# A change to a kernel

A Trainium2 kernel in Tile for eight cores. Each change is traced through the code before it is run; then its result is given, and at the end why.

## The reference

~~~python
import numpy as np
import jax
import jax.numpy as jnp
def _softmax(x, axis=-1):
    return jax.nn.softmax(x, axis=axis)
def _gelu(x):
    return jax.nn.gelu(x, approximate=True)
def _silu(x):
    return jax.nn.silu(x)
def _sigmoid(x):
    return jax.nn.sigmoid(x)
def _layernorm(x, axis=-1, eps=1e-5):
    m = jnp.mean(x, axis=axis, keepdims=True)
    v = jnp.var(x, axis=axis, keepdims=True)
    return (x - m) / jnp.sqrt(v + eps)
def _scatter_add(tgt, idx, src, axis=0):
    return tgt.at[idx].add(src)
def _segment_sum(src, seg, n):
    return jax.ops.segment_sum(src, seg, n)
kernel_name = 'mk_conv_preact_d1_conv_nchw256_20b66c'
def setup_float32(seed: int = 0):
    np.random.seed(seed)
    _w = jnp.asarray
    def _rec_inputs():
        import jax
        import jax.numpy as jnp
        _gk = jax.random.key(0)
        x = -2.928e-05 + 0.1 * jax.random.normal(jax.random.fold_in(_gk, 1), (4, 256, 64, 64), jnp.float32)
        return x
    x = _rec_inputs()
    def _L0_conv_setup():
        import jax, jax.numpy as jnp
        import numpy as np
        B, C, H, W = (4, 256, 64, 64)
        CI = C // 2
        EPS = 1e-05
        key = jax.random.key(0)
        ks = jax.random.split(key, 3)
        return {'x': jax.random.normal(ks[0], (B, C, H, W), dtype=jnp.float32) * 0.1, 'g_w': jax.random.normal(ks[1], (CI, C), dtype=jnp.float32) * 0.05, 'g_b': jnp.zeros((CI,), dtype=jnp.float32), 'W_w': jax.random.normal(ks[2], (C, CI), dtype=jnp.float32) * 0.05, 'W_b': jnp.zeros((C,), dtype=jnp.float32), 'gamma': jnp.ones((C,), dtype=jnp.float32), 'beta': jnp.zeros((C,), dtype=jnp.float32)}
    _L0_conv_all = _L0_conv_setup()
    _L0_conv_in = {k: v for k, v in _L0_conv_all.items() if k in ('g_w', 'g_b', 'W_w', 'W_b', 'gamma', 'beta', )}
    del _L0_conv_all
    return {
        "x": x,
        "L0_conv_g_w": _L0_conv_in["g_w"],
        "L0_conv_g_b": _L0_conv_in["g_b"],
        "L0_conv_W_w": _L0_conv_in["W_w"],
        "L0_conv_W_b": _L0_conv_in["W_b"],
        "L0_conv_gamma": _L0_conv_in["gamma"],
        "L0_conv_beta": _L0_conv_in["beta"],
    }
def reference_float32(x, L0_conv_g_w, L0_conv_g_b, L0_conv_W_w, L0_conv_W_b, L0_conv_gamma, L0_conv_beta):
    import jax
    import jax.numpy as jnp
    def _L0_conv_ref(x, g_w, g_b, W_w, W_b, gamma, beta):
        import jax, jax.numpy as jnp
        import numpy as np
        B, C, H, W = (4, 256, 64, 64)
        CI = C // 2
        EPS = 1e-05
        b, c, h, w = x.shape
        n = h * w
        ci = g_w.shape[0]
        g_x = jnp.einsum('oc,bchw->bohw', g_w, x) + g_b[None, :, None, None]
        g_x = g_x.reshape(b, ci, n).transpose(0, 2, 1)
        theta = x.reshape(b, c, n).transpose(0, 2, 1)
        phi = x.reshape(b, c, n)
        f = jnp.einsum('bnc,bcm->bnm', theta, phi)
        attn = jax.nn.softmax(f, axis=-1)
        y = jnp.einsum('bnm,bmc->bnc', attn, g_x)
        y = y.transpose(0, 2, 1).reshape(b, ci, h, w)
        wy = jnp.einsum('oc,bchw->bohw', W_w, y) + W_b[None, :, None, None]
        mean = wy.mean(axis=(0, 2, 3))
        var = wy.var(axis=(0, 2, 3))
        wy = (wy - mean[None, :, None, None]) * jax.lax.rsqrt(var[None, :, None, None] + EPS)
        wy = wy * gamma[None, :, None, None] + beta[None, :, None, None]
        return wy + x
    def _gn(v, G=32, eps=1e-5):
        B_, C_, H_, W_ = v.shape
        g = v.reshape(B_, G, C_ // G, H_, W_)
        m = jnp.mean(g, axis=(2, 3, 4), keepdims=True)
        s = jnp.var(g, axis=(2, 3, 4), keepdims=True)
        return ((g - m) / jnp.sqrt(s + eps)).reshape(v.shape)
    def _ln_c(v, eps=1e-6):
        m = jnp.mean(v, axis=1, keepdims=True)
        s = jnp.var(v, axis=1, keepdims=True)
        return (v - m) / jnp.sqrt(s + eps)
    def _ln_t(v, eps=1e-5):
        m = jnp.mean(v, axis=-1, keepdims=True)
        s = jnp.var(v, axis=-1, keepdims=True)
        return (v - m) / jnp.sqrt(s + eps)
    def _to_tokens(v):
        B_, C_, H_, W_ = v.shape
        return v.reshape(B_, C_, H_ * W_).transpose(0, 2, 1)
    def _from_tokens(t, like):
        B_, C_, H_, W_ = like.shape
        return t.transpose(0, 2, 1).reshape(B_, C_, H_, W_)
    x = x + _L0_conv_ref(_gn(x), L0_conv_g_w, L0_conv_g_b, L0_conv_W_w, L0_conv_W_b, L0_conv_gamma, L0_conv_beta)
    return x
_drawn_inputs = setup_float32
def setup_float32(seed=0):
    import zlib
    import numpy as np
    out = dict(_drawn_inputs(seed))
    spreads = {'L0_conv_g_b': (0.0, 0.1),
     'L0_conv_W_b': (0.0, 0.1),
     'L0_conv_gamma': (1.0, 0.2),
     'L0_conv_beta': (0.0, 0.1)}
    factors = {}
    for name, (base, spread) in spreads.items():
        noise = np.random.default_rng([zlib.crc32(name.encode()), seed]).standard_normal(out[name].shape)
        drawn = base * np.exp(spread * noise) if base else spread * noise
        out[name] = jnp.asarray(drawn.astype(out[name].dtype))
    for name, factor in factors.items():
        out[name] = (out[name] * factor).astype(out[name].dtype)
    return out
def setup_inputs():
    return {k: jnp.asarray(v).astype(jnp.bfloat16) for k, v in setup_float32(0).items()}
def reference(**inputs):
    out = reference_float32(**{k: v.astype(jnp.float32) for k, v in inputs.items()})
    return jax.tree.map(lambda v: v.astype(jnp.bfloat16), out)
~~~

## The kernel

This version passes the check below.

~~~python
import numpy as np
import concourse.bass as bass
from concourse import mybir
from concourse.libnrt import get_dma_mask_from_physical, logical_to_physical_core_id, PhysicalAddress
F32 = mybir.dt.float32
BF = mybir.dt.bfloat16
AF = mybir.ActivationFunctionType
ALU = mybir.AluOpType
AX = mybir.AxisListType
PS = bass.MemoryType.PSUM
POOL = mybir.EngineType.Pool
NP = 4096
NTOT = 4 * NP
S_SH, T_SH, N_MID = 46.0, -34.0, 256.0
N_LO, N_HI = 156.0, 386.0
HALF = 0.5 + 2.0 ** -8
CROSS = {0: (4, 6), 1: (5, 7), 2: (4, 6), 3: (5, 7)}
def input_shard_spec():
    return {}
def kernel(tc, ins, outs):
    nc = tc.nc
    x, out = ins["x"], outs[0]
    xv = x.rearrange("b (h p) y w -> p b h (y w)", p=128)
    ov = out.rearrange("b (h p) y w -> p b h (y w)", p=128)
    with tc.tile_pool(name="keep", bufs=1) as kp, tc.tile_pool(name="wk", bufs=2) as wk, \
            tc.tile_pool(name="sm", bufs=4) as sm, \
            tc.tile_pool(name="pf", bufs=2, space=PS) as pf, \
            tc.tile_pool(name="pa", bufs=4, space=PS) as pa:
        def ftile():
            return pf.tile([128, 1024], F32, name="f", tag="f")
        def atile():
            return pa.tile([128, 512], F32, name="acc", tag="acc")
        pid = nc.partition_id()
        batch = pid // 2
        half = pid % 2
        nhalf = (pid + 1) % 2
        xs = kp.tile([128, 2, NP], BF, name="xs")
        chunks = [(0, 512), (512, 512), (1024, 512), (1536, 256), (1792, 256)]
        for c0, w in chunks:
            nc.sync.dma_start(out=xs[:, :, c0:c0 + w], in_=xv[:, bass.ds(batch, 1), :, bass.ds(half * 2048 + c0, w)])
        gwr = kp.tile([128, 256], BF, name="gwr")
        nc.sync.dma_start(out=gwr[:], in_=ins["L0_conv_g_w"][:, :])
        wwr = kp.tile([128, 2, 128], BF, name="wwr")
        nc.sync.dma_start(out=wwr[:], in_=ins["L0_conv_W_w"].rearrange("(h p) c -> p h c", p=128))
        gb2 = kp.tile([128, 2, 2], BF, name="gb2")
        nc.sync.dma_start(out=gb2[:, 0, :], in_=ins["L0_conv_gamma"].rearrange("(h p) -> p h", p=128))
        nc.sync.dma_start(out=gb2[:, 1, :], in_=ins["L0_conv_beta"].rearrange("(h p) -> p h", p=128))
        xr = kp.tile([128, 2, 2, NP], BF, name="xr")
        xr3k = kp.tile([128, 2048], BF, name="xr3k")
        cs = kp.tile([128, 2, 128], F32, name="cs")
        nc.gpsimd.memset(cs[:, 0], 0.0625)
        nc.gpsimd.memset(cs[:, 1], 1.0)
        cgv = cs[:, 0].rearrange("p (j i) -> p j i", i=8)
        nc.gpsimd.affine_select(cgv, cgv, pattern=[[-8, 16], [0, 8]], compare_op=ALU.is_ge, fill=0.0, base=0, channel_multiplier=1)
        nc.gpsimd.affine_select(cgv, cgv, pattern=[[8, 16], [0, 8]], compare_op=ALU.is_ge, fill=0.0, base=7, channel_multiplier=-1)
        cg = kp.tile([128, 128], BF, name="cg")
        nc.gpsimd.tensor_scalar(cg[:], cs[:, 0], 2.0, None, op0=ALU.mult)
        nc.gpsimd.affine_select(cs[:, 1], cs[:, 1], pattern=[[-1, 128]], compare_op=ALU.is_equal, fill=0.0, base=0, channel_multiplier=1)
        idb = kp.tile([128, 128], BF, name="idb")
        nc.gpsimd.tensor_copy(idb[:], cs[:, 1])
        mhalf = kp.tile([128, 128], BF, name="mhalf")
        nc.gpsimd.memset(mhalf[:], -HALF)
        eps = kp.tile([128, 1], F32, name="eps")
        nc.vector.memset(eps[:], 1e-5)
        oneb = kp.tile([128, 1], BF, name="oneb")
        nc.vector.memset(oneb[:], 1.0)
        mh = kp.tile([128, 8], F32, name="mh")
        nc.vector.memset(mh[:], -0.5)
        wbias = kp.tile([128, 1], F32, name="wbias")
        nc.vector.memset(wbias[:], T_SH - N_MID / 2)
        st = kp.tile([128, 5, 6], F32, name="st")
        sa = kp.tile([128, 6], F32, name="sa")
        nc.vector.memset(sa[:, 5:6], 1e-5)
        p1s = atile()
        warm = ftile()
        def keep_warm(n):
            for _ in range(n):
                nc.tensor.matmul(warm[:, 0:512], cg[:], xs[:, 1, 0:512], start=True, stop=True)
        mv = kp.tile([128, 2, 3], F32, name="mv")
        bm = kp.tile([128, 2], F32, name="bm")
        gwT = kp.tile([128, 2, 128], BF, name="gwT")
        WT = kp.tile([128, 2, 128], BF, name="WT")
        mvall = kp.tile([128, 8, 6], F32, name="mvall")
        nc.gpsimd.memset(mvall[:], 0.0)
        with tc.manual_schedule(engines={mybir.EngineType.PE}):
            for i, (c0, w) in enumerate(chunks):
                nc.vector.bn_stats(st[:, i, :], xs[:, 0, c0:c0 + w])
                junk = wk.tile([128, 512], BF, name="junk", tag="T", bufs=9)
                nc.scalar.activation(junk[:, :w], xs[:, 1, c0:c0 + w], AF.Square, scale=2048.0 ** -0.5, accum_out=sa[:, i:i + 1])
                for c in range(c0, c0 + w, 256):
                    nc.tensor.matmul(p1s[:, 0:256], cg[:], xs[:, 1, c:c + 256], start=(c == 0), stop=(c == 1792))
            junk = wk.tile([128, 512], BF, name="junk", tag="T", bufs=9)
            nc.scalar.activation(junk[:, 0:256], p1s[:, 0:256], AF.Identity, scale=1.0 / 2048, accum_out=mv[:, 1, 0:1])
            nc.vector.bn_aggr(bm[:], st[:].rearrange("p k s -> p (k s)"))
            nc.vector.tensor_reduce(mv[:, 1, 2:3], sa[:], axis=AX.X, op=ALU.add)
            nc.vector.tensor_copy(mv[:, 0, 0:1], bm[:, 0:1])
            nc.vector.tensor_scalar(bm[:, 1:2], bm[:, 1:2], 1e-5, None, op0=ALU.add)
            nc.vector.tensor_scalar(mv[:, :, 1], mv[:, :, 0], -1.0, None, op0=ALU.mult)
            mv_ins = nc.vector.scalar_tensor_tensor(mv[:, 0, 2:3], bm[:, 0:1], bm[:, 0:1], bm[:, 1:2], op0=ALU.mult, op1=ALU.add)
            with tc.issue_after(mv_ins.ins):
                nc.vector.memset(xs[:, 0, 2048::512], 0.0)
            for h in range(2):
                pt = atile()
                ptb = pt[:].bitcast(BF)
                nc.tensor.transpose(ptb[:, :128], gwr[:, h * 128:(h + 1) * 128], idb[:])
                nc.tensor.transpose(ptb[:, 128:256], wwr[:, h, :], idb[:])
                nc.scalar.copy(gwT[:, h, :], ptb[:, :128])
                nc.scalar.copy(WT[:, h, :], ptb[:, 128:256])
            keep_warm(6)
            with tc.collective(replica_groups=[list(range(8))], shared_outs=[mvall[:]], sems=1) as cc:
                cc.remote_dma_broadcast_einops(mvall[:], mv[:].rearrange("p h s -> p (h s)"), remote_sem=cc.sems[0], repeat="R p f -> S p R f")
                cc.wait_inc(cc.sems[0], 16, acquire=[mvall[:]], expected_ns=2000)
            pg = atile()
            for t in range(2):
                nc.tensor.matmul(pg[:, 0:6], cs[:, 0], mvall[:, bass.ds(batch * 2 + t, 1), :].rearrange("p b s -> p (b s)"), start=(t == 0), stop=(t == 1))
            keep_warm(6)
        ab = kp.tile([128, 2, 2], F32, name="ab")
        va = kp.tile([128, 2], F32, name="va")
        nms = kp.tile([128, 2, 2], F32, name="nms")
        nm = nms[:, :, 0]
        pgo = pg[:, 0:6].rearrange("p (h s) -> p h s", h=2)
        nc.vector.tensor_copy(nms[:], pgo[:, :, 1:3])
        for h in range(2):
            nc.vector.scalar_tensor_tensor(va[:, h:h + 1], pgo[:, h, 0:1], nm[:, h:h + 1], nms[:, h, 1:2], op0=ALU.mult, op1=ALU.add)
        nc.gpsimd.tensor_tensor(ab[:, 0, :], va[:], mh[:, 0:2], ALU.pow)
        ab_ins = nc.vector.tensor_tensor(ab[:, 1, :], nm, ab[:, 0, :], ALU.mult)
        for k, (c_even, c_odd) in enumerate(((2048, 512), (2560, 0), (3072, 1536), (3584, 1024))):
            tc.keep_in_program_order(nc.sync.dma_start(
                out=xs[:, :, 2048 + k * 512:2560 + k * 512],
                in_=xv[:, bass.ds(batch, 1), :, bass.ds(nhalf * (c_even - c_odd) + c_odd, 512)]))
        for h in range(2):
            tc.keep_in_program_order(nc.sync.dma_start(out=xr[:, 0, h, :], in_=xv[:, 1, h, :]))
        loads = [(1, h, 0) for h in range(2)]
        for h in range(2):
            tc.keep_in_program_order(nc.sync.dma_start(out=xr[:, 1, h, 2048:4096], in_=xv[:, 2, h, 2048:4096]))
        UP = kp.tile([128, 16384], BF, name="UP")
        u = UP[:, 0:8192].rearrange("p (h n) -> p h n", h=2)
        phr = UP[:, 8192:12288].bitcast(F32)
        nn = kp.tile([128, 16], F32, name="nn")
        wcol = kp.tile([128, 16], F32, name="wcol")
        gk = kp.tile([128, 32, 132], BF, name="gk")
        gkf = gk[:].rearrange("p k c -> p (k c)").bitcast(F32).rearrange("p (k c) -> p k c", c=66)
        rbv = gkf[:, :, 65]
        nc.gpsimd.memset(gk[:, 0:16, 129:130], 0.0)
        def prelude(g):
            u2 = xr[:, 1, :, :]
            if g == 0:
                for k in range(2):
                    sl = slice(k * 512, (k + 1) * 512)
                    for h in range(2):
                        nc.vector.tensor_scalar(u[:, h, sl], xs[:, h, sl], nm[:, h:h + 1], ab[:, 0, h:h + 1], op0=ALU.add, op1=ALU.mult)
                    for h in range(2):
                        if h == 0 and k == 1:
                            nc.vector.tensor_tensor(u2[:, h, sl], u[:, h, sl], u[:, h, sl], ALU.mult)
                        else:
                            nc.scalar.activation(u2[:, h, sl], xs[:, h, sl], AF.Square, scale=ab[:, 0, h:h + 1], bias=ab[:, 1, h:h + 1])
                return
            sl = slice(g * 1024, (g + 1) * 1024)
            for h in range(2):
                tc.keep_in_program_order(nc.gpsimd.tensor_scalar(u[:, h, sl], xs[:, h, sl], nm[:, h:h + 1], ab[:, 0, h:h + 1], op0=ALU.add, op1=ALU.mult))
            if g == 1:
                for h in range(2):
                    tc.keep_in_program_order(nc.gpsimd.tensor_tensor(u2[:, h, sl], u[:, h, sl], u[:, h, sl], ALU.mult))
                tc.keep_in_program_order(nc.gpsimd.tensor_tensor(u2[:, 0, sl], u2[:, 0, sl], u2[:, 1, sl], ALU.add))
        def halves(g):
            return (0, 1) if g == 0 else (0,)
        def norms(g, ks=(0, 8)):
            u2 = xr[:, 1, :, g * 1024:(g + 1) * 1024]
            pn = atile()
            for k in range(*ks):
                for h in halves(g):
                    nc.tensor.matmul(pn[:, k:k + 1], u2[:, h, k * 128:(k + 1) * 128], oneb[:], start=(h == 0), stop=(h == halves(g)[-1]))
            return slice(g * 8 + ks[0], g * 8 + ks[1]), pn[:, ks[0]:ks[1]]
        def biases(ts, pn):
            nc.vector.tensor_scalar(rbv[:, ts], pn, -HALF, S_SH, op0=ALU.mult, op1=ALU.add)
        def weights(ts, pn):
            nc.vector.tensor_scalar(nn[:, ts], pn, N_HI, None, op0=ALU.min)
            nc.scalar.activation(wcol[:, ts], nn[:, ts], AF.Exp, bias=wbias[:], scale=HALF)
        def shift(g, k):
            u2 = xr[:, 1, :, g * 1024:(g + 1) * 1024]
            f = atile()
            for h in halves(g):
                nc.tensor.matmul(f[:], mhalf[:], u2[:, h, k * 512:(k + 1) * 512], start=(h == 0), stop=(h == halves(g)[-1]))
            return f
        def copyshift(g, k, f):
            nc.scalar.copy(phr[:, g * 1024 + k * 512:g * 1024 + (k + 1) * 512], f[:])
        def values(t4):
            f = atile()
            for k in range(4):
                for h in range(2):
                    nc.tensor.matmul(f[:, k * 128:(k + 1) * 128], u[:, h, (t4 + k) * 128:(t4 + k + 1) * 128], gwT[:, h, :], start=(h == 0), stop=(h == 1))
            return f
        def weighted(t4, f):
            w = wcol[:, t4:t4 + 4].unsqueeze(2)
            nc.vector.tensor_tensor(gk[:, t4:t4 + 4, 0:128], f[:].rearrange("p (k c) -> p k c", k=4), w.broadcast_to([128, 4, 128]), ALU.mult)
            nc.vector.tensor_copy(gk[:, t4:t4 + 4, 128:129], w)
        for g in range(2):
            prelude(g)
        psend = kp.tile([128, 12, 129], F32, name="psend")
        PLACE = {4: 0, 5: 4, 6: 8, 7: 0}
        precv = kp.tile([128, 16, 129], F32, name="precv")
        yT = kp.tile([128, 4, 512], BF, name="yT")
        ws = kp.tile([128, 62], F32, name="ws")
        wsr = ws[:, 0:60].rearrange("p (h k s) -> p h k s", h=2, s=6)
        wsall = kp.tile([128, 8, 62], F32, name="wsall")
        T = {}
        def qkdiag(j, keys, low, hooks=None):
            e = wk.tile([128, 10, 128], BF, name="e", tag="e3" if j == 3 else "e", bufs=1 if j == 3 else 8)
            t = wk.tile([128, 10, 128], BF, name="T", bufs=9)
            base = (0, 4, 7, 9)
            for tt in range(2):
                f = ftile()
                fs = wk.tile([128, 2, 512], F32, name="fs", tag="fs")
                for i in range(2):
                    k0 = j * 512 + (tt * 2 + i) * 128
                    for h in range(2):
                        nc.tensor.matmul(f[:, i * 512 + (tt * 2 + i) * 128:(i + 1) * 512], u[:, h, k0:k0 + 128], u[:, h, k0:(j + 1) * 512],
                                         start=(h == 0), stop=(h == 1))
                if hooks is not None and tt == 0:
                    yield
                for i in range(2):
                    r = tt * 2 + i
                    k0, c0 = j * 512 + r * 128, r * 128
                    fr = f[:, i * 512 + c0:(i + 1) * 512]
                    nc.vector.tensor_tensor(fs[:, i, c0:], fr, phr[:, k0:(j + 1) * 512], ALU.add)
                    if hooks is not None and r in hooks:
                        hooks[r]()
                    nc.scalar.activation(e[:, base[r]:base[r] + 4 - r, :].rearrange("p c n -> p (c n)"), fs[:, i, c0:], AF.Exp, bias=rbv[:, j * 4 + r:j * 4 + r + 1])
                    keys.append((j * 4 + r, lambda q, r=r: e[:, base[r] + q - r, :], tuple(range(r, 4))))
                if tt == 1:
                    nc.sync.dma_start_transpose(out=t[:, 0:9], in_=e[:, 0:9].rearrange("p c n -> p (c n)"))
                yield
            for c in range(1, 4):
                low.append((j * 4 + c, lambda q, c=c: t[:, base[q] + c - q, :], tuple(range(c))))
        def qkb(j, b, keys):
            cj = slice(j * 512, (j + 1) * 512)
            e = wk.tile([128, 4, 512], BF, name="e", bufs=8)
            for tt in range(2):
                f = ftile()
                for i in range(2):
                    k0 = b * 512 + (tt * 2 + i) * 128
                    for h in range(2):
                        nc.tensor.matmul(f[:, i * 512:(i + 1) * 512], u[:, h, k0:k0 + 128], u[:, h, cj], start=(h == 0), stop=(h == 1))
                fs = wk.tile([128, 2, 512], F32, name="fs", tag="fs")
                nc.vector.tensor_tensor(fs[:], f[:].rearrange("p (i n) -> p i n", i=2),
                                        phr[:, cj].unsqueeze(1).broadcast_to([128, 2, 512]), ALU.add)
                for i in range(2):
                    kt = b * 4 + tt * 2 + i
                    nc.scalar.activation(e[:, tt * 2 + i, :], fs[:, i, :], AF.Exp, bias=rbv[:, kt:kt + 1])
                if tt == 0:
                    yield
            t = wk.tile([128, 4, 4, 128], BF, name="T", bufs=9)
            nc.sync.dma_start_transpose(out=t[:].rearrange("p q c r -> p (q c) r"), in_=e[:].rearrange("p t n -> p (t n)"))
            T[(j, b)] = t
            keys += [(b * 4 + t_, lambda q, e=e, t_=t_: e[:, t_, q * 128:(q + 1) * 128], (0, 1, 2, 3)) for t_ in range(4)]
            if (j, b) in ((0, 2), (0, 3)):
                lb, lh, lk = loads.pop(0)
                lsl = slice(lk * 2048, (lk + 1) * 2048)
                tc.keep_in_program_order(nc.sync.dma_start(out=xr[:, lb, lh, lsl], in_=xv[:, lb + 1, lh, lsl]))
            yield
        def mix(gen, *work):
            mm = [w for ws_ in work for w in ws_]
            for n in (len(mm) // 2, len(mm)):
                next(gen)
                while mm and n > 0:
                    mm.pop(0)()
                    n -= 1
            for w in mm:
                w()
            for _ in gen:
                pass
        def tkeys(j, only=None):
            keys = []
            for (a, b), t in T.items():
                if b == j and only in (None, a):
                    keys += [(a * 4 + c, lambda q, t=t, c=c: t[:, q, c, :], (0, 1, 2, 3)) for c in range(4)]
            return keys
        def av(keys, acc, first, last, qs=(0, 1, 2, 3)):
            mm = [(kt, q, lhs) for kt, lhs, kq in keys for q in kq if q in qs]
            calls = []
            for n, (kt, q, lhs) in enumerate(mm):
                start = first and all(m[1] // 2 != q // 2 for m in mm[:n])
                stop = last and all(m[1] // 2 != q // 2 for m in mm[n + 1:])
                calls.append(lambda kt=kt, q=q, lhs=lhs, start=start, stop=stop: nc.tensor.matmul(
                    acc[q // 2][:, (q % 2) * 256:(q % 2) * 256 + 129], lhs(q), gk[:, kt, :129], start=start, stop=stop))
            return calls
        def run(calls):
            for c in calls:
                c()
        def aview(a):
            return a[:].rearrange("p (q c) -> p q c", q=2)[:, :, 0:129]
        stat_no = [0]
        def clamp(q):
            nc.vector.tensor_scalar(precv[:, q, 128:129], precv[:, q, 128:129], 1e-37, None, op0=ALU.max)
        def reciprocals(j, n=4, q0=0):
            rd = sm.tile([128, 4, 1], F32, name="rd")
            tc.keep_in_program_order(nc.vector.reciprocal(rd[:, :n], precv[:, j * 4 + q0:j * 4 + q0 + n, 128:129]))
            return rd
        def divide(j, rd, n=4, q0=0, dve=0):
            z = precv[:, j * 4 + q0:j * 4 + q0 + n, :]
            y = wk.tile([128, 4, 128], BF, name="y", bufs=3)
            if dve:
                nc.vector.tensor_tensor(y[:, :dve], z[:, :dve, 0:128], rd[:, :dve].broadcast_to([128, dve, 128]), ALU.mult)
            for q in range(dve, n):
                nc.scalar.activation(y[:, q, :], z[:, q, 0:128], AF.Copy, scale=rd[:, q, :])
            return y
        def project(j, y, n=4, q0=0, tile=atile):
            f = tile()
            fb = f[:].bitcast(BF)
            for q in range(n):
                nc.tensor.transpose(fb[:, q * 128:(q + 1) * 128], y[:, q, :], idb[:])
            yt = yT[:, j, q0 * 128:(q0 + n) * 128]
            nc.scalar.copy(yt, fb[:, 0:n * 128])
        def products(j, n=4, q0=0):
            f = ftile() if n > 2 else atile()
            w = 512 if n > 2 else 256
            fh = [f[:, h * w:h * w + n * 128] for h in range(2)]
            for h in range(2):
                nc.tensor.matmul(fh[h], WT[:, h, :], yT[:, j, q0 * 128:(q0 + n) * 128], start=True, stop=True)
            stat_no[0] += 1
            return stat_no[0] - 1, fh
        def stats(p, hs=(0, 1)):
            for h in hs:
                nc.vector.bn_stats(wsr[:, h, p[0], :], p[1][h])
        yall = UP[:].rearrange("p (s r n) -> p s r n", s=4, r=8)
        def arms():
            for arm in tc.SwitchCoreId([POOL], n=128):
                log = arm.logical
                base = log - log % 8
                def to(r):
                    me = logical_to_physical_core_id(log, 0)
                    ph = logical_to_physical_core_id(base + r, 0)
                    pa_ = PhysicalAddress.from_phys(ph)
                    mask = 0xFFFF if ph == me else get_dma_mask_from_physical(me, ph)
                    return dict(pid=pa_.pnc, routing_id=pa_.rid, dma_engine_mask=mask)
                n0 = 0
                for r in range(8):
                    a_, b_ = logical_to_physical_core_id(base + r, 0), logical_to_physical_core_id(base, 0)
                    n0 += 16 if a_ == b_ else bin(get_dma_mask_from_physical(a_, b_)).count("1")
                yield log % 8, to, n0
        PEO = mybir.EngineType.PE
        yp = kp.tile([128, 12, 129], F32, name="yp")
        def new():
            return [atile(), atile()]
        def send(j, acc):
            for i in range(2):
                last = nc.vector.tensor_copy(psend[:, PLACE[j] + 2 * i:PLACE[j] + 2 * i + 2, :], aview(acc[i]))
            return last
        def keep(j, acc):
            for i in range(2):
                nc.scalar.copy(yp[:, j * 4 + 2 * i:j * 4 + 2 * i + 2, :], aview(acc[i]))
        def add(j, acc):
            for i in range(2):
                q = slice(j * 4 + 2 * i, j * 4 + 2 * i + 2)
                nc.vector.tensor_tensor(yp[:, q, :], aview(acc[i]), yp[:, q, :], ALU.add)
        def merge(j):
            q = slice(j * 4, j * 4 + 4)
            nc.vector.tensor_tensor(precv[:, q, :], precv[:, q, :], yp[:, q, :], ALU.add)
        K = {(j, b): [] for j in range(4) for b in list(range(j, 4)) + list(CROSS[j])}
        L = {j: [] for j in range(4)}
        def blk(j, b):
            return qkdiag(j, K[j, j], L[j]) if b == j else qkb(j, b, K[j, b])
        def exchange(c0):
            with tc.collective(replica_groups=[list(range(8))], shared_outs=[precv[:, c0 * 4:c0 * 4 + 8]], sems=1, alternate_barrier_sems=True) as cc:
                (r_ex,) = cc.sems
                for rank, to, n0 in arms():
                    for i in range(2):
                        d, q = (c0 + (i ^ (rank % 2))) * 4, PLACE[4 + c0 + i]
                        cc.remote_dma(precv[:, d:d + 4, :], psend[:, q:q + 4, :], remote_sem=r_ex, **to(rank ^ 1))
                    cc.wait_inc(r_ex, 32, acquire=[precv[:, c0 * 4:c0 * 4 + 8]], expected_ns=3500)
        with tc.manual_schedule(engines={PEO, mybir.EngineType.DVE, mybir.EngineType.Activation}):
            g00 = qkdiag(0, K[0, 0], L[0], hooks={1: lambda: weights(*pn0)})
            next(g00)
            sh0 = shift(0, 0)
            pn0 = norms(0, (0, 4))
            nc.vector.tensor_copy(phr[:, 0:256], sh0[:, 0:256])
            nc.scalar.copy(phr[:, 256:512], sh0[:, 256:512])
            biases(*pn0)
            for _ in g00:
                pass
            pn1 = norms(0, (4, 8))
            biases(*pn1)
            weights(*pn1)
            weighted(0, values(0))
            g01 = blk(0, 1)
            sh1 = shift(0, 1)
            copyshift(0, 1, sh1)
            next(g01)
            next(g01)
            weighted(4, values(4))
            acc0 = new()
            mix(blk(1, 1), av(K[0, 0], acc0, True, False))
        with tc.manual_schedule(engines={PEO}):
            gbf = kp.tile([128, 2, 2], F32, name="gbf")
            tc.keep_in_program_order(nc.gpsimd.tensor_copy(gbf[:], gb2[:]))
            pn2 = norms(1)
            biases(*pn2)
            weights(*pn2)
            for k in range(2):
                copyshift(1, k, shift(1, k))
            mix(blk(0, 2), av(K[0, 1], acc0, False, False))
            for t4 in (8, 12):
                weighted(t4, values(t4))
            nc.vector.tensor_reduce(ws[:, 60:61], rbv[:, 0:16], axis=AX.X, op=ALU.min)
            nc.vector.tensor_reduce(ws[:, 61:62], rbv[:, 0:16], axis=AX.X, op=ALU.max)
            mix(blk(0, 3), av(L[0], acc0, False, False))
            for g in (2, 3):
                prelude(g)
            with tc.collective(replica_groups=[list(range(8))], shared_outs=[gk[:, 16:32]], sems=1, alternate_barrier_sems=True) as cc:
                (r_g,) = cc.sems
                for rank, to, n0 in arms():
                    for i in range(4):
                        d = 16 + 4 * (i ^ (1 - rank % 2))
                        cc.remote_dma(gkf[:, d:d + 4, :], gkf[:, 4 * i:4 * i + 4, :], remote_sem=r_g, **to(rank ^ 1))
                    cc.wait_inc(r_g, 64, acquire=[gk[:, 16:32]], expected_ns=3500)
            mix(blk(1, 2), av(K[0, 2], acc0, False, False))
            mix(blk(1, 3), av(K[0, 3], acc0, False, True))
            keep(0, acc0)
            pga = atile()
            for t in range(2):
                nc.tensor.matmul(pga[:, 0:24].rearrange("p (b s) -> p b s", s=6), cs[:, 0], mvall[:].rearrange("p (b t) s -> p b t s", t=2)[:, :, t, :],
                                 start=(t == 0), stop=(t == 1))
            gst = kp.tile([128, 4, 2, 3], F32, name="gst")
            aball = kp.tile([128, 4, 4], F32, name="aball")
            A1 = kp.tile([128, 4, 2], F32, name="A1")
            B1 = kp.tile([128, 4, 2], F32, name="B1")
            nc.scalar.copy(gst[:].rearrange("p b h s -> p (b h s)"), pga[:, 0:24])
            nc.vector.tensor_tensor(A1[:], gst[:, :, :, 0], gst[:, :, :, 1], ALU.mult)
            nc.vector.tensor_tensor(A1[:], A1[:], gst[:, :, :, 2], ALU.add)
            nc.gpsimd.tensor_tensor(aball[:, :, 0:2], A1[:], mh[:].rearrange("p (b h) -> p b h", h=2), ALU.pow)
            nc.vector.tensor_tensor(aball[:, :, 2:4], gst[:, :, :, 1], aball[:, :, 0:2], ALU.mult)
            nc.vector.tensor_tensor(B1[:], aball[:, :, 2:4], gbf[:, 1, :].unsqueeze(1).broadcast_to([128, 4, 2]), ALU.add)
            nc.gpsimd.tensor_scalar(A1[:], aball[:, :, 0:2], 1.0, None, op0=ALU.add)
            tiles = [(b, gg, h) for g0 in range(2) for b in range(4) for gg in (g0, g0 + 2) for h in range(2)]
            raw3 = [UP[:, 12288:14336], UP[:, 14336:16384], xr3k[:]]
            xr3 = [None, None, xr3k[:]]
            def res(b, gg, h):
                sl = slice(gg * 1024, (gg + 1) * 1024)
                if b == 3:
                    return xr3[2 * h + gg // 2][:, gg % 2 * 1024:gg % 2 * 1024 + 1024]
                return xs[:, h, sl] if b == 0 else xr[:, b - 1, h, sl]
            def residual1(b, gg, h):
                r = x_ = res(b, gg, h)
                if b == 3:
                    x_ = raw3[2 * h + gg // 2][:, gg % 2 * 1024:gg % 2 * 1024 + 1024]
                return nc.gpsimd.tensor_scalar(r, x_, A1[:, b, h:h + 1], B1[:, b, h:h + 1], op0=ALU.mult, op1=ALU.add)
            def residual(b, ks=range(4)):
                for _, gg, h in [t for t in tiles if t[0] == b and 2 * t[2] + t[1] // 2 in ks]:
                    tc.keep_in_program_order(residual1(b, gg, h))
            acc1 = new()
            mix(blk(2, 2), av(K[1, 1], acc1, True, False), av(tkeys(1, 0), acc1, False, False))
            mix(blk(2, 3), av(K[1, 2], acc1, False, False), av(L[1], acc1, False, False))
            residual(0)
            for i in range(3):
                tc.keep_in_program_order(nc.sync.dma_start(out=raw3[i], in_=xv[:, 3, i // 2, i % 2 * 2048:i % 2 * 2048 + 2048]))
            mix(blk(3, 3), av(K[1, 3], acc1, False, True))
            keep(1, acc1)
            acc2 = new()
            mix(blk(0, 4), av(K[2, 2], acc2, True, False), av(L[2], acc2, False, False))
            mix(blk(2, 4), av(K[2, 3], acc2, False, False), av(tkeys(2, 0), acc2, False, False))
            residual(1)
            mix(blk(1, 5), av(tkeys(2, 1), acc2, False, True))
            keep(2, acc2)
            acc4 = new()
            mix(blk(3, 5), av(tkeys(4, 0), acc4, True, False))
            residual(2)
            residual(3, (2,))
            mix(blk(0, 6), av(tkeys(4, 2), acc4, False, True))
            send(4, acc4)
            acc5 = new()
            mix(blk(2, 6), av(tkeys(5, 1), acc5, True, False))
            mix(blk(1, 7), av(tkeys(5, 3), acc5, False, True))
            send(5, acc5)
        exchange(0)
        with tc.manual_schedule(engines={PEO}):
            accb = new()
            mix(blk(3, 7), av(K[0, 4], accb, True, False), av(K[0, 6], accb, False, True))
            add(0, accb)
            acc6 = new()
            run(av(tkeys(6, 0), acc6, True, False))
            run(av(tkeys(6, 2), acc6, False, True))
            send(6, acc6)
            raw3.append(wk.tile([128, 2048], BF, name="xr3", tag="e", bufs=8))
            tc.keep_in_program_order(nc.sync.dma_start(out=raw3[3][:], in_=xv[:, 3, 1, 2048:4096]))
            xr3.append(raw3[3])
            for i in range(2):
                xr3[i] = wk.tile([128, 2048], BF, name="xr3", tag="fs")
            residual(3, (0, 1))
        tc.keep_in_program_order(nc.gpsimd.memset(wsall[:], 0.0))
        with tc.manual_schedule(engines={PEO}):
            sdum = sm.tile([128, 1], F32, name="sdum")
            nc.scalar.activation(sdum[:], K[3, 7][3][1](3)[:, 0:1], AF.Sqrt)
            acc1 = new()
            run(av(K[1, 5], acc1, True, False))
            run(av(K[1, 7], acc1, False, True))
            add(1, acc1)
            clamp(slice(0, 8))
            merge(0)
            rd0 = reciprocals(0)
            y0 = divide(0, rd0, dve=4)
            merge(1)
            rd1 = reciprocals(1)
            y1 = divide(1, rd1)
            accb = new()
            run(av(K[2, 4], accb, True, False))
            run(av(K[2, 6], accb, False, True))
            add(2, accb)
            acc7 = new()
            run(av(tkeys(7, 1), acc7, True, False))
            acc3 = new()
            own3 = [K[3, 3], tkeys(3, 0), tkeys(3, 1), tkeys(3, 2), L[3], K[3, 5], K[3, 7]]
            c01 = [c for i, k in enumerate(own3) for c in av(k, acc3, i == 0, i == 6, qs=(0, 1))]
            c23 = [c for i, k in enumerate(own3) for c in av(k, acc3, i == 0, i == 6, qs=(2, 3))]
            run(c01[:24])
            run(av(tkeys(7, 3), acc7, False, True))
            send(7, acc7)
            project(0, y0, tile=ftile)
            run(c01[24:36])
            p0 = products(0)
            project(1, y1)
            stats(p0)
            run(c01[36:])
            p1_ = products(1)
        exchange(2)
        residual(3, (3,))
        with tc.manual_schedule(engines={PEO, mybir.EngineType.DVE, mybir.EngineType.Activation}):
            def total(q0, part):
                q = slice(q0, q0 + part.shape[1])
                nc.vector.tensor_tensor(precv[:, q, :], part, precv[:, q, :], ALU.add)
            clamp(slice(8, 16))
            merge(2)
            rd2 = reciprocals(2)
            y2 = divide(2, rd2, dve=4)
            total(12, aview(acc3[0]))
            rd3a = reciprocals(3, 2, 0)
            stats(p1_)
            run(c23[:26])
            project(2, y2)
            y3a = divide(3, rd3a, 2, 0)
            run(c23[26:40])
            p2 = products(2)
            stats(p2, (0,))
            run(c23[40:])
            project(3, y3a, 2, 0)
            total(14, aview(acc3[1]))
            rd3b = reciprocals(3, 2, 2)
            p3a = products(3, 2, 0)
            y3b = divide(3, rd3b, 2, 2, dve=1)
            project(3, y3b, 2, 2)
            stats(p2, (1,))
            stats(p3a)
            stats(products(3, 2, 2))
            warm = ftile()
            keep_warm(8)
        with tc.collective(replica_groups=[list(range(8))], shared_outs=[UP[:], wsall[:]], sems=3, alternate_barrier_sems=True) as cc:
            r_a, r_y, r_m = cc.sems
            for rank, to, n0 in arms():
                for j in range(4):
                    if j == 3:
                        cc.remote_dma(wsall[:, rank, :], ws[:], remote_sem=r_m, **to(0))
                    cc.remote_dma(yall[:, j, rank, :], yT[:, j, :], remote_sem=r_y if j > 1 else r_a, **to(0))
                if rank == 0:
                    cc.wait_inc(r_a, 2 * n0, acquire=[UP[:, 0:8192]], expected_ns=1000)
                    cc.wait_inc(r_m, n0, acquire=[wsall[:]], expected_ns=1500)
                    cc.wait_inc(r_y, 2 * n0, acquire=[UP[:, 8192:16384]], expected_ns=3000)
        SRC = {0: (0, 0), 1: (0, 1), 2: (1, 0), 3: (1, 1)}
        KIND = "HDHCBPBCPBCBPBCBPBCBPBCBPBCBCBCB"
        with tc.If(pid == 0):
            mw = kp.tile([128, 2, 2], F32, name="mw")
            sd = kp.tile([128, 2], F32, name="sd")
            sc = kp.tile([128, 2], F32, name="sc")
            dg = gwr[:].rearrange("p (h c) -> p h c", h=2)
            tb = kp.tile([128, 2], F32, name="tb")
            Ws = kp.tile([128, 2, 128], BF, name="Ws")
            ok = kp.tile([128, 3], F32, name="ok")
            okb = kp.tile([128, 1], BF, name="okb")
            oki = kp.tile([1, 1], mybir.dt.int32, name="oki")
            def coefficients():
                nc.scalar.activation(sd[:], mw[:, :, 1], AF.Sqrt, bias=eps[:])
                nc.vector.scalar_tensor_tensor(tb[:], mw[:, :, 0], -1.0, gbf[:, 0, :], op0=ALU.mult, op1=ALU.mult)
                nc.vector.reciprocal(sd[:], sd[:])
                nc.vector.tensor_tensor(sc[:], sd[:], gbf[:, 0, :], ALU.mult)
                nc.vector.tensor_tensor(tb[:], sd[:], tb[:], ALU.mult)
                for h in range(2):
                    nc.vector.tensor_scalar(dg[:, h, :], idb[:], sc[:, h:h + 1], None, op0=ALU.mult)
                p1 = atile()
                for h in range(2):
                    nc.tensor.matmul(p1[:, h * 128:(h + 1) * 128], wwr[:, h, :], dg[:, h, :], start=True, stop=True)
                return p1
            def scaled(p1):
                nc.scalar.copy(Ws[:], p1[:, 0:256].rearrange("p (h c) -> p h c", h=2))
            with tc.manual_schedule(engines={PEO, mybir.EngineType.DVE, mybir.EngineType.Activation, mybir.EngineType.Pool, mybir.EngineType.SP}):
                for h in range(2):
                    nc.vector.bn_aggr(mw[:, h, :], wsall[:, :, h * 30:(h + 1) * 30])
                first = []
                for b, gg, h in tiles[:3]:
                    f = ftile() if len(first) < 2 else None
                    fk = [f[:, 0:512], f[:, 512:1024]] if f is not None else [atile()[:], atile()[:]]
                    for k in range(2):
                        nc.tensor.matmul(fk[k], WT[:, h, :], yall[:, SRC[gg][1] * 2 + k, 2 * b + SRC[gg][0], :], start=True, stop=True)
                    first.append(fk)
                warm = atile()
                keep_warm(5)
                p1 = coefficients()
                os = {}
                def half(n, k, act):
                    b, gg, h = tiles[n]
                    if n not in os:
                        os[n] = wk.tile([128, 1024], BF, name="o", tag="T", bufs=9)
                    o = os[n][:, k * 512:(k + 1) * 512]
                    if act:
                        nc.scalar.activation(o, first[n][k], AF.Identity, bias=tb[:, h:h + 1], scale=sc[:, h:h + 1])
                    else:
                        nc.vector.tensor_scalar(o, first[n][k], sc[:, h:h + 1], tb[:, h:h + 1], op0=ALU.mult, op1=ALU.add)
                def addhalf(n, k, eng):
                    b, gg, h = tiles[n]
                    o = os[n][:, k * 512:(k + 1) * 512]
                    eng.tensor_tensor(o, o, res(b, gg, h)[:, k * 512:(k + 1) * 512], ALU.add)
                    nc.sync.dma_start(out=ov[:, b, h, gg * 1024 + k * 512:gg * 1024 + (k + 1) * 512], in_=o)
                half(0, 0, True)
                half(1, 0, False)
                addhalf(1, 0, nc.vector)
                addhalf(0, 0, nc.gpsimd)
                half(0, 1, True)
                scaled(p1)
                half(1, 1, False)
                half(2, 0, True)
                addhalf(0, 1, nc.vector)
                addhalf(1, 1, nc.vector)
                addhalf(2, 0, nc.vector)
                half(2, 1, True)
                addhalf(2, 1, nc.vector)
                late, stores, fs_ = [], [], {}
                def product(n):
                    b, gg, h = tiles[n]
                    rr, part = SRC[gg]
                    r = res(b, gg, h)
                    ys = [yall[:, part * 2 + k, 2 * b + rr, :] for k in range(2)]
                    if KIND[n] == "B":
                        fs_[n] = [atile()[:] for k in range(2)]
                        for k in range(2):
                            nc.tensor.matmul(fs_[n][k], Ws[:, h, :], ys[k], start=True, stop=True)
                        return
                    f = ftile()
                    for k in range(2):
                        k5 = slice(k * 512, (k + 1) * 512)
                        if KIND[n] == "C":
                            nc.tensor.matmul(f[:, k5], idb[:], r[:, k5], start=True, stop=False)
                        nc.tensor.matmul(f[:, k5], (Ws if KIND[n] == "C" else WT)[:, h, :], ys[k], start=(KIND[n] != "C"), stop=True)
                    fs_[n] = f[:]
                def flush(n):
                    for d in [d for d in late if d[0] <= n]:
                        d[1]()
                        late.remove(d)
                    for d in sorted(stores, key=lambda t: t[0]):
                        if d[0] <= n:
                            nc.sync.dma_start(out=d[1], in_=d[2])
                            stores.remove(d)
                for n, (b, gg, h) in enumerate(tiles):
                    if n < 3:
                        continue
                    r = res(b, gg, h)
                    o = wk.tile([128, 1024], BF, name="o", tag="T", bufs=9)
                    kind = KIND[n]
                    dst = ov[:, b, h, gg * 1024:(gg + 1) * 1024]
                    if n == 16:
                        nc.vector.tensor_reduce(ok[:, 0:1], wsall[:, :, 60], axis=AX.X, op=ALU.min)
                        nc.vector.tensor_reduce(ok[:, 1:2], wsall[:, :, 61], axis=AX.X, op=ALU.max)
                        nc.gpsimd.tensor_scalar(ok[:, 0:1], ok[:, 0:1], S_SH - HALF * N_HI, None, op0=ALU.is_ge)
                        nc.gpsimd.tensor_scalar(ok[:, 1:2], ok[:, 1:2], S_SH - HALF * N_LO, None, op0=ALU.is_le)
                        nc.gpsimd.tensor_tensor(okb[:], ok[:, 0:1], ok[:, 1:2], ALU.mult)
                    if kind != "B" and 3 < n < 31 and KIND[n + 1] == "B":
                        product(n + 1)
                    if n not in fs_:
                        product(n)
                    f = fs_.pop(n)
                    if kind == "B":
                        for k in range(2):
                            k5 = slice(k * 512, (k + 1) * 512)
                            nc.vector.scalar_tensor_tensor(o[:, k5], f[k], tb[:, h:h + 1], r[:, k5], op0=ALU.add, op1=ALU.add)
                            if n in (4, 6, 31):
                                nc.sync.dma_start(out=dst[:, k5], in_=o[:, k5])
                        if n in (4, 6):
                            continue
                    else:
                        nc.scalar.activation(o[:], f, AF.Identity, bias=tb[:, h:h + 1], scale=1.0 if kind == "C" else sc[:, h:h + 1])
                        if kind == "P":
                            nc.gpsimd.tensor_tensor(o[:], o[:], r, ALU.add)
                        elif kind == "A":
                            late.append((n + 1, lambda o=o, r=r: nc.vector.tensor_tensor(o[:], o[:], r, ALU.add)))
                    if n < 31:
                        stores.append((n + {"P": 5, "A": 1}.get(kind, 0), dst, o[:]))
                    flush(n if n < 30 else 99)
                pk = atile()
                nc.tensor.matmul(pk[0:1, 0:1], okb[:], oneb[:], start=True, stop=True)
                nc.scalar.copy(oki[:], pk[0:1, 0:1])
            n_ok = nc.values_load(oki[0:1, 0:1], min_val=0, max_val=128)
            with tc.If(n_ok < 128):
                xf, uf = xs, xr[:, 0]
                yf = UP[:].rearrange("p (b n) -> p b n", b=4)
                nc.vector.memset(gk[:, :, 128:129], 1.0)
                for b in range(4):
                    nc.sync.dma_start(out=xf[:], in_=xv[:, b])
                    for h in range(2):
                        nc.vector.tensor_scalar(uf[:, h, :], xf[:, h, :], aball[:, b, h:h + 1], aball[:, b, 2 + h:3 + h], op0=ALU.mult, op1=ALU.add)
                    for t in range(32):
                        f = atile()
                        for h in range(2):
                            nc.tensor.matmul(f[:, 0:128], uf[:, h, t * 128:(t + 1) * 128], gwT[:, h, :], start=(h == 0), stop=(h == 1))
                        nc.vector.tensor_copy(gk[:, t, 0:128], f[:, 0:128])
                    with tc.For_i(0, 32, 1) as i:
                        uq = [uf[:, h, bass.ds(i * 128, 128)] for h in range(2)]
                        mx = sm.tile([128, 9], F32, name="mx", bufs=2)
                        for c in range(8):
                            f = ftile()
                            for h in range(2):
                                nc.tensor.matmul(f[:, 0:512], uq[h], uf[:, h, c * 512:(c + 1) * 512], start=(h == 0), stop=(h == 1))
                            nc.vector.tensor_reduce(mx[:, c:c + 1], f[:, 0:512], axis=AX.X, op=ALU.max)
                        nc.vector.tensor_reduce(mx[:, 8:9], mx[:, 0:8], axis=AX.X, op=ALU.max)
                        nc.vector.tensor_scalar(mx[:, 8:9], mx[:, 8:9], -1.0, None, op0=ALU.mult)
                        ya = atile()
                        for c in range(8):
                            f = ftile()
                            for h in range(2):
                                nc.tensor.matmul(f[:, 0:512], uq[h], uf[:, h, c * 512:(c + 1) * 512], start=(h == 0), stop=(h == 1))
                            e = wk.tile([128, 2, 512], BF, name="ef", tag="T", bufs=9)
                            nc.scalar.activation(e[:, 0, :], f[:, 0:512], AF.Exp, bias=mx[:, 8:9])
                            pt = atile()
                            for t in range(4):
                                nc.tensor.transpose(pt[:].bitcast(BF)[:, t * 128:(t + 1) * 128], e[:, 0, t * 128:(t + 1) * 128], idb[:])
                            nc.vector.tensor_copy(e[:, 1, :], pt[:].bitcast(BF)[:, 0:512])
                            for t in range(4):
                                nc.tensor.matmul(ya[:, 0:129], e[:, 1, t * 128:(t + 1) * 128], gk[:, c * 4 + t, 0:129], start=(c + t == 0), stop=(c == 7 and t == 3))
                        rd = sm.tile([128, 4, 1], F32, name="rd")
                        nc.vector.reciprocal(rd[:, 0], ya[:, 128:129])
                        y = wk.tile([128, 4, 128], BF, name="y", bufs=3)
                        nc.vector.tensor_scalar(y[:, 0], ya[:, 0:128], rd[:, 0], None, op0=ALU.mult)
                        pt = atile()
                        nc.tensor.transpose(pt[:].bitcast(BF)[:, 0:128], y[:, 0], idb[:])
                        nc.vector.tensor_copy(yf[:, b, bass.ds(i * 128, 128)], pt[:].bitcast(BF)[:, 0:128])
                sf = wk.tile([128, 2, 32, 6], F32, name="sf", bufs=1)
                for c in range(32):
                    f = ftile()
                    for h in range(2):
                        nc.tensor.matmul(f[:, h * 512:(h + 1) * 512], WT[:, h, :], yf[:, c // 8, (c % 8) * 512:(c % 8 + 1) * 512], start=True, stop=True)
                        nc.vector.bn_stats(sf[:, h, c, :], f[:, h * 512:(h + 1) * 512])
                for h in range(2):
                    nc.vector.bn_aggr(mw[:, h, :], sf[:, h].rearrange("p c s -> p (c s)"))
                scaled(coefficients())
                for b in range(4):
                    nc.sync.dma_start(out=xf[:], in_=xv[:, b])
                    for gg in range(4):
                        for h in range(2):
                            sl = slice(gg * 1024, (gg + 1) * 1024)
                            nc.vector.tensor_scalar(xf[:, h, sl], xf[:, h, sl], A1[:, b, h:h + 1], B1[:, b, h:h + 1], op0=ALU.mult, op1=ALU.add)
                            o = wk.tile([128, 1024], BF, name="o", tag="T", bufs=9)
                            for k in range(2):
                                k5 = slice(gg * 1024 + k * 512, gg * 1024 + (k + 1) * 512)
                                f = atile()
                                nc.tensor.matmul(f[:], Ws[:, h, :], yf[:, b, k5], start=True, stop=True)
                                nc.vector.scalar_tensor_tensor(o[:, k * 512:(k + 1) * 512], f[:], tb[:, h:h + 1], xf[:, h, k5], op0=ALU.add, op1=ALU.add)
                            nc.sync.dma_start(out=ov[:, b, h, sl], in_=o[:])
~~~

## The check

Each version is built for the chip and then run in the instruction-level simulator with its race detector on. The run must end, and the outputs must be finite and agree with the reference within bounds. A version can fail by a data race, a semaphore race, a deadlock, NaN or inf, wrong values, a read of memory that it has not written, or a refusal by the build. The simulator fills memory that was never written with NaN and refuses most reads of bytes that still belong to an earlier tile. Tile gives a tile its slot at its first write; tiles of one tag take their slots in the order in which the code first writes them, while other ready work may be reordered; a deadlock over slots is found when the kernel is built.

## Change 1, to the kernel above

~~~diff
--- before.py
+++ after.py
@@ -204,7 +204,7 @@
         wsr = ws[:, 0:60].rearrange("p (h k s) -> p h k s", h=2, s=6)
         wsall = kp.tile([128, 8, 62], F32, name="wsall")
         T = {}
-        def qkdiag(j, keys, low, hooks=None):
+        def qkdiag(j, keys, low, early=False):
             e = wk.tile([128, 10, 128], BF, name="e", tag="e3" if j == 3 else "e", bufs=1 if j == 3 else 8)
             t = wk.tile([128, 10, 128], BF, name="T", bufs=9)
             base = (0, 4, 7, 9)
@@ -216,15 +216,13 @@
                     for h in range(2):
                         nc.tensor.matmul(f[:, i * 512 + (tt * 2 + i) * 128:(i + 1) * 512], u[:, h, k0:k0 + 128], u[:, h, k0:(j + 1) * 512],
                                          start=(h == 0), stop=(h == 1))
-                if hooks is not None and tt == 0:
+                if early and tt == 0:
                     yield
                 for i in range(2):
                     r = tt * 2 + i
                     k0, c0 = j * 512 + r * 128, r * 128
                     fr = f[:, i * 512 + c0:(i + 1) * 512]
                     nc.vector.tensor_tensor(fs[:, i, c0:], fr, phr[:, k0:(j + 1) * 512], ALU.add)
-                    if hooks is not None and r in hooks:
-                        hooks[r]()
                     nc.scalar.activation(e[:, base[r]:base[r] + 4 - r, :].rearrange("p c n -> p (c n)"), fs[:, i, c0:], AF.Exp, bias=rbv[:, j * 4 + r:j * 4 + r + 1])
                     keys.append((j * 4 + r, lambda q, r=r: e[:, base[r] + q - r, :], tuple(range(r, 4))))
                 if tt == 1:
@@ -369,13 +367,13 @@
                         cc.remote_dma(precv[:, d:d + 4, :], psend[:, q:q + 4, :], remote_sem=r_ex, **to(rank ^ 1))
                     cc.wait_inc(r_ex, 32, acquire=[precv[:, c0 * 4:c0 * 4 + 8]], expected_ns=3500)
         with tc.manual_schedule(engines={PEO, mybir.EngineType.DVE, mybir.EngineType.Activation}):
-            g00 = qkdiag(0, K[0, 0], L[0], hooks={1: lambda: weights(*pn0)})
+            g00 = qkdiag(0, K[0, 0], L[0], early=True)
             next(g00)
             sh0 = shift(0, 0)
             pn0 = norms(0, (0, 4))
-            nc.vector.tensor_copy(phr[:, 0:256], sh0[:, 0:256])
-            nc.scalar.copy(phr[:, 256:512], sh0[:, 256:512])
+            copyshift(0, 0, sh0)
             biases(*pn0)
+            weights(*pn0)
             for _ in g00:
                 pass
             pn1 = norms(0, (4, 8))
@@ -396,14 +394,14 @@
             pn2 = norms(1)
             biases(*pn2)
             weights(*pn2)
-            for k in range(2):
-                copyshift(1, k, shift(1, k))
             mix(blk(0, 2), av(K[0, 1], acc0, False, False))
             for t4 in (8, 12):
                 weighted(t4, values(t4))
             nc.vector.tensor_reduce(ws[:, 60:61], rbv[:, 0:16], axis=AX.X, op=ALU.min)
             nc.vector.tensor_reduce(ws[:, 61:62], rbv[:, 0:16], axis=AX.X, op=ALU.max)
             mix(blk(0, 3), av(L[0], acc0, False, False))
+            for k in range(2):
+                copyshift(1, k, shift(1, k))
             for g in (2, 3):
                 prelude(g)
             with tc.collective(replica_groups=[list(range(8))], shared_outs=[gk[:, 16:32]], sems=1, alternate_barrier_sems=True) as cc:
~~~

### Trace

1. The hunks in order:
- `qkdiag` signature: `hooks=None` becomes `early=False`; no buffer.
- `qkdiag` body: the first `yield` is keyed on `early`, and the call `hooks[r]()` between the `fs` add and the Exp goes.
- Opening block: `g00` takes `early=True`. The split copy of `sh0` into `phr[:, 0:512]` (DVE and ACT halves) becomes `copyshift(0, 0, sh0)` on ACT. `weights(*pn0)` follows `biases(*pn0)` directly (`nn`, `wcol`, columns 0:4).
- PE-scheduled block: the `copyshift(1, k, shift(1, k))` pair moves from before `mix(blk(0, 2), ...)` to after `mix(blk(0, 3), ...)`. It touches `phr[:, 1024:2048]`, `xr[:, 1, 0, 1024:2048]` and tag `acc`.

2. Generator control. Previously only `g00` passed `hooks`, so only it had the extra yield; now only it passes `early=True`. `next(g00)` stops after the four matmuls of tt=0, and the `for` drains the rest. Other callers see two yields as before. No `hooks` name survives in the body. Closed.

3. Can the opening block's fixed DVE and ACT orders lock? ACT: copy `sh0` to `phr[:, 0:512]`, Exp for `wcol[:, 0:4]`, Exp r=0, and on. DVE: `rbv` from `pn0`, `nn` min, `fs` adds. The ACT copy needs only PE's shift. The `wcol` Exp needs the `nn` min, which sits ahead of every `fs` add. The first add needs the ACT copy. Each wait points to earlier work, so no cycle forms. `copyshift(0, 0)` writes columns 0 to 511, the same bytes as the two old copies, and `f[:]` is an fp32 PSUM tile that ACT may read. `values(0)` uses `wcol[:, 0:4]` later, after the Exp. Closed.

4. PSUM slots at the moved call: tag `acc` has 4 buffers. `acc0` holds two, and each `shift(1, k)` takes one, freed by its ACT copy. Nothing else in this stretch holds an `acc` tile open, since `values(8)` and `values(12)` were consumed by `weighted`. No lock.

5. Is `phr[:, 1024:2048]` needed before its new write? `blk(0, 2)` and `blk(0, 3)` have j=0 and read `phr[:, 0:512]`; `blk(1, 2)` and `blk(1, 3)` read 512:1024. `blk(2, 2)` is the first reader of 1024:1536, and it comes later. Written in time.

6. Does the source of `shift(1, k)` still hold u² sums at its new place? It reads `u2 = xr[:, 1, :, g * 1024:(g + 1) * 1024]` with g=1 and `halves(1) = (0,)`, hence `xr[:, 1, 0, 1024:2048]`. `prelude(1)` filled this with u² summed over the halves. But `loads = [(1, h, 0) for h in range(2)]`, and at the end of `qkb` for (0, 2) the first entry is popped: lb=1, lh=0, lk=0, so `dma_start(out=xr[:, 1, 0, 0:2048], in_=xv[:, 2, 0, 0:2048])`. That covers exactly 1024:2048. The (0, 3) load covers half 1, which `shift(1, k)` does not read.

7. The order is fixed by the trace: `norms(1)` reads u2, the DMA overwrites it (Tile orders that write-after-read), then `shift(1, 0)` and `shift(1, 1)` read what the DMA wrote. Tile places a wait on the DMA, so this is no race and no unwritten read. The bytes are batch 2's raw x, spread about 0.1.

8. Size of the effect. Correct `phr` is about -0.504·|u_q|², near -129 for |u|²≈256. Now it is -0.504 times a sum of 128 values of spread 0.1, i.e. a magnitude around 0.6. In `qkdiag(2, ...)`, a diagonal entry gives Exp of |u|² + 0 - 0.504·|u|² + 46, about 127 + 46 = 173. Even at the norm floor of 156 it is about 123. fp32 and bf16 overflow above about 88.7, so `e` becomes inf on every diagonal of chunks 2 and 3.

9. Could the fallback hide it? `ok` comes from `ws[:, 60:62]`, the min and max of `rbv[:, 0:16]`, which `biases` still computes from the correct norms. The fallback stays off. The inf entries enter the numerator and the column 128 sum of `acc2` and `acc3`; reciprocal gives 0 and inf·0 gives NaN in `y`, then in `yT`, the statistics and `out`.

10. Weighing: the reordered opening block and slots hold. The overwritten u2 is met on every schedule, and its first visible sign is Exp overflow in `blk(2, 2)`, ahead of any comparison of finite values. The forecast is inf, then NaN.

Verdict before the run: it produces NaN or inf (chance of passing: 2 in 100).

### Result

The version produced NaN or inf.

~~~text
concourse.bass_interp.WorkerFailure: Worker process crashed during simulation: 1 (exit code 1), 2 (exit code 1), 3 (exit code 1), 4 (exit code 1), 5 (exit code 1), 6 (exit code 1), 7 (exit code 1), 8 (exit code 1)
Worker 1 raised bass_rust.NonfiniteError: dt.float32@fs_1259_set:[[1024, 128], [1, 512]]_acted has 128 nonfinite elements, 0.1953125%
(The other workers' errors are in this exception's `raised`, and on stderr.)
~~~

## Trying a fix

Steps 6 to 8 found this fault. The message fits the fp32 `fs` tile: row pitch 1024, read over 512 columns at r=0 of likely `qkdiag(2, ...)`. One diagonal entry in each of 128 rows gives 128 of 65536, the printed 0.1953125%.

~~~diff
--- before.py
+++ after.py
@@ -252,5 +252,5 @@
             T[(j, b)] = t
             keys += [(b * 4 + t_, lambda q, e=e, t_=t_: e[:, t_, q * 128:(q + 1) * 128], (0, 1, 2, 3)) for t_ in range(4)]
-            if (j, b) in ((0, 2), (0, 3)):
+            if (j, b) in ((1, 2), (1, 3)):
                 lb, lh, lk = loads.pop(0)
                 lsl = slice(lk * 2048, (lk + 1) * 2048)
~~~

Both loads into `xr[:, 1, h, 0:2048]` now follow `shift(1, k)` in the code, so Tile makes the one into half 0, which `shift(1, k)` reads, wait for its reads. Blocks (1, 2) and (1, 3) run once each, so two pops meet two entries. The first reader of the loaded x is `residual(2)`, after `blk(3, 5)`. No tile or slot is added; the small remaining risk is a fault that the overflow hid. Chance of passing: 94 in 100.

The patched version passed the check.

The pass confirms that later loads end the overflow with the shifts left at their new place; the patched version was not run on a chip. The patch cures the fault. It gives up issuing the two batch 2 loads during (0, 2) and (0, 3). Moving only the shifts back before `mix(blk(0, 2), ...)` would also mend it, at the cost of that hunk. The opening-block hunks were not tested alone.

## Why change 1 failed

A scratch buffer must be read before the code issues the write that reuses its bytes, because Tile keeps program order between an overwrite and a later read. The rule comes from the code: `xr[:, 1, 0, 1024:2048]` serves first as u² scratch, then as batch 2's x. Before the change, both shifts stood ahead of `mix(blk(0, 2), ...)`, whose generator issues the first load.

On a chip the same ordered instructions would read the same wrong bytes, so the result would be wrong there too (not run); only whether Exp returns inf or a saturated value is left open.

The trace in hindsight. The forecast was right, by the real cause. Step 6 decided it, and steps 7 and 8 gave the order and the size. Two wordings are off, and neither bears on the verdict. In step 3 it is `weighted(0, ...)` that reads `wcol[:, 0:4]`, since `values(0)` reads only `u` and `gwT`. In step 6 the load spans 0:2048, so it contains 1024:2048 and does not cover exactly that range. The result bears out the overflow at an Exp; that the block is `blk(2, 2)` remains likely, since the message names none. The NaN of step 9 was not reached: the run stopped at a nonfinite activation. The closures of steps 2 to 5 are consistent with the patched version, which keeps every hunk of change 1.

To carry over. When a read of a scratch buffer is moved later past other code, list the writes that code issues, loads inside generators included, and compare their byte ranges with the buffer. Tile orders the overwrite without complaint, so the only sign is in the values.
